# Conditioned low-rank residual layer, shared gated MLP and routed expert MLPs

A Trainium2 kernel in Tile, and a series of changes to it. Each change is traced through the code, then its result is given.

The kernel turns 4096 rows of `x` into transposed fp16 high and low halves, multiplies them by `base_layer` plus twice the identity, and adds a low-rank term per block whose factors `xab` come from `cond` through `w2_piece` and `w2_end`. The result `x2` is kept in `xt` and in DRAM as `x2d`; `scores` feeds a router whose sort in `dispatch` gives every expert whole slots of 128 rows. `shared_blocks` is a generator that runs the shared MLP block by block on TensorE while its caller places loads, low-rank steps and sorting between the yields. Tiles of one tag share a fixed number of slots, PSUM is filled by four `py` banks and one each of `p1`, `p3`, `tr` and `rs`, and tracked reads and writes of each tile order the engines. The expert results are gathered back by `sl`, weighted by `gate` and added to the shared result before the store to `out`.

## The inputs

The reference program's inputs, by name, type and shape:

~~~text
x: float32 [8, 512, 512]
cond_1024: float32 [8, 512]
L0_cond_base_layer: float32 [512, 512]
L0_cond_w1: float32 [512, 512]
L0_cond_b1: float32 [512]
L0_cond_w2: float32 [512, 8192]
L0_cond_b2: float32 [8192]
L0_cond_ln_g: float32 [512]
L0_cond_ln_b: float32 [512]
L1_cond_router_W: float32 [1024, 8]
L1_cond_router_bias: float32 [8]
L1_cond_w1: float32 [512, 1024]
L1_cond_w3: float32 [512, 1024]
L1_cond_w2: float32 [1024, 512]
L1_cond_W1e: float32 [8, 512, 512]
L1_cond_W2e: float32 [8, 512, 512]
~~~

## The kernel

This version passes the check below.

~~~python
from contextlib import ExitStack
import concourse.bass as bass
import concourse.tile as tile
from concourse import mybir
from concourse.masks import make_identity
from concourse._compat import with_exitstack
F32 = mybir.dt.float32
F16 = mybir.dt.float16
I32 = mybir.dt.int32
U32 = mybir.dt.uint32
AF = mybir.ActivationFunctionType
ALU = mybir.AluOpType
AX = mybir.AxisListType
P = 128
D = 512
NB = 8
NT = 32
NE = 8
HS = 1024
RANK = 8
NSLOT = 71
NFULL = 64
WHERE = 8
NST = 5
PRE = (0, 5, 3, 4, 1)
POST = (2, 6, 7)
LN_EPS = 1e-5
SX = 16.0
SBASE = 16.0
SXA = 64.0
SH = 64.0
SW = 1024.0
SZ = 4.0
SG = 0.25
PASSES = ((0, 0), (0, 1), (1, 0))
@with_exitstack
def cond_resid_kernel(
    ctx: ExitStack,
    tc: tile.TileContext,
    x: bass.AP,
    cond: bass.AP,
    base_layer: bass.AP,
    c_w1: bass.AP,
    c_b1: bass.AP,
    c_w2: bass.AP,
    c_b2: bass.AP,
    ln_g: bass.AP,
    ln_b: bass.AP,
    router_W: bass.AP,
    router_bias: bass.AP,
    s_w1: bass.AP,
    s_w3: bass.AP,
    s_w2: bass.AP,
    W1e: bass.AP,
    W2e: bass.AP,
    out: bass.AP,
):
    nc = tc.nc
    PSUM = bass.MemoryType.PSUM
    xf = x.flatten_outer_dims()
    cst = ctx.enter_context(tc.tile_pool(name="cst", bufs=1, side="left"))
    big = ctx.enter_context(tc.tile_pool(name="big", bufs=1, side="left"))
    dram = ctx.enter_context(tc.tile_pool(name="dram", bufs=1, space=bass.MemoryType.DRAM))
    ps = ctx.enter_context(tc.tile_pool(name="ps", bufs=1, space=PSUM))
    x2d = dram.tile([NT * P, 2 * D], F16, name="x2d")
    bd = dram.tile([NB * 4 * P, D], F32, name="bd")
    yd = dram.tile([NSLOT * P, D], F32, name="yd")
    def bank(tag, bufs, name, shape=(P, 512), dtype=F32):
        return ps.tile(list(shape), dtype, tag=tag, bufs=bufs, name=name)
    def split(hi, lo, src, scale, lo_engine=None):
        nc.scalar.activation(hi, src, AF.Copy, scale=scale)
        (lo_engine or nc.vector).scalar_tensor_tensor(lo, src, scale, hi, op0=ALU.mult, op1=ALU.subtract)
    identF = cst.tile([P, P], F32, name="identF")
    make_identity(nc, identF)
    bias8 = cst.tile([P, NE], F32, name="bias8")
    s_all = cst.tile([P, NT, NE], F32, name="s_all")
    r16 = cst.tile([P, 4, 16], F16, name="r16")
    tb = cst.tile([P, NB, NE], F32, name="tb")
    sl = cst.tile([P, 2, NT], U32, name="sl")
    gate = cst.tile([P, 2, NT], F32, name="gate")
    ids = cst.tile([P, NSLOT], U32, name="ids")
    eidx = cst.tile([1, NSLOT + 1], I32, name="eidx")
    xt = big.tile([P, NB, 4, 2, 4, P], F16, name="xt")
    ws1 = big.tile([P, 2, 4, HS], F16, name="ws1")
    ws3 = big.tile([P, 2, 4, HS], F16, name="ws3")
    ws2 = big.tile([P, 2, 8, D], F16, name="ws2")
    wk = ctx.enter_context(tc.tile_pool(name="wk", bufs=1, side="left", reuse_waits="tile"))
    w2e = xt.rearrange("p e t h c m -> p e (t h c m)").rearrange("p e (h c o) -> p e h c o", h=2, c=4)
    room = [w[:, h].rearrange("p c n -> p (c n)")[:, k * 2048 : (k + 1) * 2048] for w in (ws1, ws3) for h in range(2) for k in range(2)]
    w2st, w2hl = room[:NST], [v.rearrange("p (h w) -> p h w", h=2) for v in room[NST:]]
    w2st = [v.bitcast(F32) for v in w2st]
    ws2v = ws2.rearrange("p a f o -> p (a f o)")
    xbp = ws2v[:, 0 : NB * 4 * P].rearrange("p (b c m) -> p b c m", b=NB, c=4)
    y0a = ws2v[:, 4096:8192].bitcast(F32).rearrange("p (t o) -> p t o", t=4)
    def transposed(dst, src):
        nc.sync.dma_start_transpose(dst, src)
    def stile(tag, bufs, name, shape=(P, D), dtype=F32):
        return wk.tile(list(shape), dtype, tag=tag, bufs=bufs, name=name)
    def shared_blocks(blocks):
        prev = None
        def second(lo, hi):
            b, f, a, py, _ = prev
            for t in range(lo, hi):
                for i, (ha, hw) in enumerate(PASSES):
                    nc.tensor.matmul(
                        py[t],
                        a[:, ha, t * P : (t + 1) * P],
                        ws2[:, hw, f, :],
                        start=(f == 0 and i == 0),
                        stop=(f == 7 and i == 2),
                    )
        def finished():
            b, f, _, py, finish = prev
            if f == 7:
                for t in range(4):
                    finish(b, t, py[t])
        py = None
        for b, xsrc, finish in blocks:
            for f in range(8):
                pp = []
                for i, w in enumerate((ws1, ws3)):
                    pp.append(bank(("p1", "p3")[i], 1, f"pp{b}_{f}_{i}"))
                    n = 0
                    for c in range(4):
                        for hw, hx in PASSES:
                            nc.tensor.matmul(
                                pp[i],
                                w[:, hw, c, f * P : (f + 1) * P],
                                xsrc[:, :, hx, c, :],
                                start=(n == 0),
                                stop=(n == 11),
                            )
                            n += 1
                    yield b, f, i
                s = stile("s", 2, f"s{b}_{f}")
                nc.scalar.activation(s, pp[0], AF.Silu, scale=1.0 / SW)
                mark["dve"] = nc.vector.tensor_tensor(s, pp[1], s, op=ALU.mult)
                a = stile("aT", 2, f"a{b}_{f}", (P, 2, D), F16)
                split(a[:, 0, :], a[:, 1, :], s, SG / SW)
                if prev is not None:
                    second(0, 2)
                    yield b, f, 2
                    second(2, 4)
                    finished()
                    yield b, f, 3
                if f == 0:
                    py = [bank("py", 4, f"py{b}_{t}") for t in range(4)]
                prev = (b, f, a, py, finish)
        yield None
        second(0, 4)
        finished()
    mark = {}
    KS = 1.0 / (SG * SW * 3.0)
    spot = cst.tile([P, 1], F32, name="spot")
    def warm_table(func):
        nc.scalar.activation(spot, identF[:, 0:1], func)
    rest = {}
    def preload(b, t):
        if t < 4 and b != PRE[-1]:
            rest[b, t] = wtile("xg", 3, f"rest{b}_{t}", (P, 2 * D), F16)
            r0 = b * 512 + t * P
            nc.sync.dma_start(rest[b, t], x2d[r0 : r0 + P, :])
    def finish_pre(b, t, py):
        r0 = b * 512 + t * P
        acc = stile("fx", 3, f"facc{b}_{t}")
        if b == PRE[-1]:
            if t % 2:
                nc.scalar.activation(acc, py, AF.Copy, scale=KS)
            else:
                nc.vector.tensor_scalar_mul(acc, py, KS)
        else:
            xh = rest.pop((b, t))
            nc.vector.scalar_tensor_tensor(acc, py, KS, xh[:, 0:D], op0=ALU.mult, op1=ALU.add)
            nc.vector.tensor_tensor(acc, acc, xh[:, D : 2 * D], op=ALU.add)
            preload(b, t + 2)
        nc.sync.dma_start(bd[r0 : r0 + P, :], acc)
    with ExitStack() as c12:
        p12 = c12.enter_context(tc.tile_pool(name="p12", bufs=1, side="right", reuse_waits="tile"))
        identH = p12.tile([P, P], F16, name="identH")
        nc.vector.tensor_copy(identH, identF)
        y0r = p12.tile([P, 2, 4, D], F32, name="y0r")
        def y0_of(b, t):
            if b == 0:
                return y0a[:, t, :]
            if b < 3:
                return y0r[:, b - 1, t, :]
            return early(b + 3)[:, t, :]
        b1sb = p12.tile([P, 4], F32, name="b1sb")
        rwsb = p12.tile([P, 8, NE], F32, name="rwsb")
        b2sb = p12.tile([P, 2, 4, RANK], F32, name="b2sb")
        bw = p12.tile([P, 2, 4, D], F16, name="bw")
        def early(b):
            v = xt[:, b].rearrange("p t h c m -> p (t h c m)").bitcast(F32)
            return v.rearrange("p (c o) -> p c o", c=4)
        def base_weights(c):
            st = early(5)[:, c, :]
            nc.sync.dma_start(st, base_layer[c * P : (c + 1) * P, :])
            d = st[:, c * P : (c + 1) * P]
            nc.vector.scalar_tensor_tensor(d, identF, 2.0, d, op0=ALU.mult, op1=ALU.add)
            split(bw[:, 0, c, :], bw[:, 1, c, :], st, SBASE)
        def x_load(b, h):
            xs = p12.tile([P, 2, D], F32, tag="stg", bufs=4, name=f"xs{b}_{h}")
            r0 = b * 512 + h * 256
            nc.sync.dma_start(xs, xf[r0 : r0 + 256, :].rearrange("(t p) c -> p t c", p=P))
            return xs
        def x_turn(b, t, xs):
            pt = bank(("tr", "rs")[t % 2], 1, f"xp{b}_{t}", (P, 4, P))
            for c in range(4):
                nc.tensor.transpose(pt[:, c, :], xs[:, c * P : (c + 1) * P], identF)
            split(xt[:, b, t, 0], xt[:, b, t, 1], pt, SX)
        def x_block(b):
            for h in range(2):
                xs = x_load(b, h)
                for i in range(2):
                    x_turn(b, 2 * h + i, xs[:, i, :])
        def base_mm(po, b, t, stop):
            n = 0
            for c in range(4):
                for hx, hb in PASSES:
                    nc.tensor.matmul(
                        po,
                        xt[:, b, t, hx, c, :],
                        bw[:, hb, c, :],
                        start=(n == 0),
                        stop=(stop and n == 11),
                    )
                    n += 1
        def base_block(b):
            for t in range(4):
                po = bank(("p1", "p3")[t % 2], 1, f"pb{b}_{t}")
                base_mm(po, b, t, True)
                nc.scalar.activation(y0_of(b, t), po, AF.Copy, scale=1.0 / (SX * SBASE))
        ones8 = p12.tile([NB, P], F32, name="ones8")
        nc.vector.memset(ones8, 1.0)
        opening = c12.enter_context(ExitStack())
        opening.enter_context(
            tc.manual_schedule(engines={mybir.EngineType.DVE, mybir.EngineType.Activation})
        )
        cond_sb = p12.tile([NB, D], F32, tag="x2", bufs=2, name="cond_sb")
        gb = w2hl[-1][:NB].rearrange("p h w -> p (h w)").bitcast(F32).rearrange("p (a d) -> p a d", a=2)
        warm_table(AF.Sqrt)
        for t in range(4):
            xs = p12.tile([P, D], F32, tag="stg", bufs=4, name=f"xs0_{t}")
            nc.sync.dma_start(xs, xf[t * P : (t + 1) * P, :])
            base_weights(t)
            if t == 0:
                nc.sync.dma_start(cond_sb, cond)
                nc.sync.dma_start(gb[:, 0, :], ln_g[None, :].to_broadcast([NB, D]))
                nc.sync.dma_start(gb[:, 1, :], ln_b[None, :].to_broadcast([NB, D]))
            x_turn(0, t, xs)
            if t == 2:
                cT = p12.tile([P, 2, 4, NB], F32, name="cT")
                pct = bank("py", 4, "pct", (P, 2, 4, NB))
                for i, src in enumerate((ae, cond_sb)):
                    for c in range(4):
                        nc.tensor.transpose(pct[:, i, c, :], src[:, c * P : (c + 1) * P], identF[:NB, :NB])
                nc.vector.tensor_copy(cT, pct)
            if t == 1:
                stats = p12.tile([NB, 6], F32, name="stats")
                nc.vector.bn_stats(stats, cond_sb)
                mv = p12.tile([NB, 2], F32, name="mv")
                nc.vector.bn_aggr(mv, stats)
                ve = p12.tile([NB, 1], F32, name="ve")
                nc.vector.tensor_scalar_add(ve, mv[:, 1:2], LN_EPS)
                rec = p12.tile([NB, 1], F32, name="rec")
                nc.vector.reciprocal(rec, ve)
                rs0 = p12.tile([NB, 1], F32, name="rs0")
                nc.scalar.activation(rs0, rec, AF.Sqrt)
                warm_table(AF.Gelu)
                tn = p12.tile([NB, 1], F32, name="tn")
                nc.vector.tensor_mul(tn, rs0, rs0)
                nc.vector.tensor_mul(tn, tn, ve)
                nc.vector.tensor_scalar(tn, tn, -0.5, 1.5, op0=ALU.mult, op1=ALU.add)
                rs = p12.tile([NB, 1], F32, name="rs")
                nc.vector.tensor_mul(rs, rs0, tn)
                ae = p12.tile([NB, D], F32, tag="x2", bufs=2, name="ae")
                nc.vector.tensor_scalar(ae, cond_sb, mv[:, 0:1], rs, op0=ALU.subtract, op1=ALU.mult)
                nc.vector.tensor_mul(ae, ae, gb[:, 0, :])
                nc.vector.tensor_add(ae, ae, gb[:, 1, :])
        w1st = early(7)
        for h in range(2):
            nc.sync.dma_start(
                w1st[:, 2 * h : 2 * h + 2, :],
                c_w1[h * 256 : (h + 1) * 256, :].rearrange("(c p) j -> p c j", p=P),
            )
        with nc.allow_non_contiguous_dma(reason="small vectors"):
            nc.sync.dma_start(b1sb, c_b1.rearrange("(c p) -> p c", p=P))
        pht = bank("py", 4, "pht", (P, 4, NB))
        for j in range(4):
            for c in range(4):
                nc.tensor.matmul(
                    pht[:, j, :],
                    w1st[:, c, j * P : (j + 1) * P],
                    cT[:, 0, c, :],
                    start=(c == 0),
                    stop=(c == 3),
                )
        hF = p12.tile([P, 4, NB], F32, name="hF")
        opening.close()
        for j in range(4):
            nc.scalar.activation(hF[:, j, :], pht[:, j, :], AF.Gelu, bias=b1sb[:, j : j + 1])
        h16 = p12.tile([P, 4, 16], F16, name="h16")
        split(h16[:, :, 0:8], h16[:, :, 8:16], hF, SH)
        x_block(1)
        with nc.allow_non_contiguous_dma(reason="small vectors"):
            nc.sync.dma_start(rwsb, router_W.rearrange("(c p) e -> p c e", p=P))
            nc.sync.dma_start(b2sb, c_b2.rearrange("(a c p r) -> p a c r", a=2, p=P, r=RANK))
        nc.sync.dma_start(bias8, router_bias[None, :].to_broadcast([P, NE]))
        split(r16[:, :, 0:8], r16[:, :, 8:16], rwsb[:, 0:4, :], SW)
        ptl = bank("py", 4, "ptl", (NB, NE))
        for c in range(4):
            nc.tensor.matmul(
                ptl, cT[:, 1, c, :], rwsb[:, 4 + c, :], start=(c == 0), stop=(c == 3)
            )
        tl = p12.tile([NB, NE], F32, name="tl")
        nc.vector.tensor_copy(tl, ptl)
        tld = p12.tile([NB, NB, NE], F32, name="tld")
        nc.vector.tensor_tensor(
            tld,
            tl[:, None, :].to_broadcast([NB, NB, NE]),
            identF[:NB, :NB, None].to_broadcast([NB, NB, NE]),
            op=ALU.mult,
        )
        ptb = bank("py", 4, "ptb", (P, NB, NE))
        nc.tensor.matmul(ptb, ones8, tld, start=True, stop=True)
        nc.vector.tensor_copy(tb, ptb)
        pxw = [bank("py", 4, f"pxw{a}", (P, 4, RANK, 16)) for a in range(2)]
        xab = [p12.tile([P, 4 * RANK, NB], F32, tag="sz", bufs=6, name=f"xab{a}") for a in range(2)]
        xap = p12.tile([P, NB, 4, 64], F16, name="xap")
        nc.gpsimd.memset(xap.rearrange("p b c m -> p (b c m)").bitcast(F32), 0.0)
        nc.gpsimd.memset(xbp.rearrange("p b c m -> p (b c m)").bitcast(F32), 0.0)
        zero = xbp.rearrange("p b c m -> p (b c m)").bitcast(F32).rearrange("p (n o) -> p n o", o=D)
        for i in range(NFULL, NSLOT, 4):
            n = min(4, NSLOT - i)
            nc.sync.dma_start(
                yd[i * P : (i + n) * P, :].rearrange("(n p) o -> p n o", p=P), zero[:, :n, :]
            )
        xbt = p12.tile([P, NB, D], F16, name="xbt")
        def w2_piece(n):
            a, ch, kc = n // 16, (n // 4) % 4, n % 4
            st, wh = w2st[n % NST], w2hl[n % (8 - NST)]
            c0 = a * 4096 + ch * 1024
            nc.sync.dma_start(st, c_w2[kc * P : (kc + 1) * P, c0 : c0 + 1024])
            split(wh[:, 0, :], wh[:, 1, :], st, SW)
            for r in range(RANK):
                for hw in range(2):
                    nc.tensor.matmul(
                        pxw[a][:, ch, r, :],
                        wh[:, hw, :].rearrange("p (d r) -> p r d", r=RANK)[:, r, :],
                        h16[:, kc, :],
                        start=(ch == 0 and kc == 0 and r == 0 and hw == 0),
                        stop=(ch == 3 and kc == 3 and r == RANK - 1 and hw == 1),
                        skip_group_check=True,
                    )
        def w2_end(a):
            xr = p12.tile([P, 4 * RANK, NB], F32, tag="x2", bufs=2, name=f"xr{a}")
            nc.vector.tensor_reduce(
                xr, pxw[a].rearrange("p c r (h b) -> p (c r) b h", h=2), AX.X, ALU.add
            )
            nc.vector.scalar_tensor_tensor(
                xab[a],
                xr,
                1.0 / (SH * SW),
                b2sb[:, a].rearrange("p c r -> p (c r)")[:, :, None].to_broadcast([P, 4 * RANK, NB]),
                op0=ALU.mult,
                op1=ALU.add,
            )
            v = xab[a].rearrange("p (c r) b -> p b c r", c=4)
            dst = (xap, xbp)[a]
            hi = dst[:, :, :, 0:8]
            nc.scalar.activation(hi, v, AF.Copy, scale=SXA)
            lo = dst[:, :, :, 8:16] if a == 0 else dst[:, :, :, 16:24]
            for c in range(4):
                nc.vector.scalar_tensor_tensor(
                    lo[:, :, c], v[:, :, c], SXA, hi[:, :, c], op0=ALU.mult, op1=ALU.subtract
                )
            if a == 0:
                for g in (16, 32):
                    nc.vector.tensor_copy(dst[:, :, :, g : g + 16], dst[:, :, :, 0:16])
            else:
                for g in (8, 32, 40):
                    nc.vector.tensor_copy(dst[:, :, :, g : g + 8], hi)
                nc.vector.tensor_copy(dst[:, :, :, 24:32], lo)
                nc.vector.tensor_copy(dst[:, :, :, 64:128], dst[:, :, :, 0:64])
                for b in range(NB):
                    pt = bank(("tr", "rs")[b % 2], 1, f"xbtp{b}", (P, 4, P), F16)
                    for c in range(4):
                        nc.tensor.transpose(pt[:, c, :], xbp[:, b, c, :], identH)
                    nc.vector.tensor_copy(xbt[:, b, :], pt.rearrange("p c o -> p (c o)"))
        szs = {}
        def lowrank_z(b, tag="py", bufs=4):
            pz = bank(tag, bufs, f"pz{b}")
            for c in range(4):
                for hx in range(2):
                    nc.tensor.matmul(
                        pz[64 * hx : 64 * hx + 64, :],
                        xap[:, b, c, :],
                        xt[:, b, :, hx, c, :],
                        start=(c == 0),
                        stop=(c == 3),
                    )
            szs[b] = sz = p12.tile([P, 512], F16, tag="sz", bufs=6, name=f"sz{b}")
            k = SZ / (SX * SXA)
            nc.scalar.activation(sz, pz, AF.Copy, scale=k)
            for lo in (32, 96):
                v = slice(lo, lo + 32)
                nc.vector.scalar_tensor_tensor(
                    sz[v, :], pz[v, :], k, sz[v, :], op0=ALU.mult, op1=ALU.subtract
                )
        for b in range(5):
            if b:
                x_block(b + 1)
            for n in range(8 * b - 1 if b else 0, 8 * b + 7):
                if n < 32:
                    w2_piece(n)
                    if n == 15:
                        w2_end(0)
                    if n == 31:
                        w2_end(1)
            base_block(b)
        lowrank_z(0)
        lowrank_z(5)
        def x2_tile(b, t, fused, tag="tr", po=None):
            if po is None:
                po = bank(tag, 1, f"pl{b}_{t}")
                if fused:
                    base_mm(po, b, t, False)
            nc.tensor.matmul(po, szs[b][:, t * P : (t + 1) * P], xbt[:, b, :], start=not fused, stop=True)
            xh = p12.tile([P, 2, D], F16, tag="x2h", bufs=3, name=f"x2h{b}_{t}")
            if fused:
                split(xh[:, 0, :], xh[:, 1, :], po, 1.0 / (SX * SBASE))
            else:
                x2 = p12.tile([P, D], F32, tag="x2", bufs=2, name=f"x2_{b}_{t}")
                nc.vector.scalar_tensor_tensor(
                    x2, po, 1.0 / (SZ * SXA), y0_of(b, t), op0=ALU.mult, op1=ALU.add
                )
                split(xh[:, 0, :], xh[:, 1, :], x2, 1.0)
            r0 = b * 512 + t * P
            xh = xh.rearrange("p h c -> p (h c)")
            transposed(xt[:, b, t].rearrange("p h c m -> p (h c) m"), xh)
            nc.sync.dma_start(x2d[r0 : r0 + P, :], xh)
        def scores(b, t):
            for c in range(4):
                for hx in range(2):
                    nc.tensor.matmul(
                        prt[:, b, t, :],
                        xt[:, b, t, hx, c, :],
                        r16[:, c, :],
                        start=(c == 0 and hx == 0),
                        stop=(c == 3 and hx == 1),
                    )
            if t == 3:
                lg = s_all[:, 4 * b : 4 * b + 4, :]
                nc.vector.tensor_reduce(
                    lg, prt[:, b].rearrange("p t (h e) -> p t e h", h=2), AX.X, ALU.add
                )
                nc.vector.scalar_tensor_tensor(
                    lg,
                    lg,
                    1.0 / SW,
                    tb[:, b : b + 1, :].to_broadcast([P, 4, NE]),
                    op0=ALU.mult,
                    op1=ALU.add,
                )
        def x_late(b, t):
            xs = p12.tile([P, D], F32, tag="stg", bufs=4, name=f"xs{b}_{t}")
            r0 = b * 512 + t * P
            nc.sync.dma_start(xs, xf[r0 : r0 + P, :])
            xh = p12.tile([P, 2, D], F16, tag="x2h", bufs=3, name=f"xh{b}_{t}")
            split(xh[:, 0, :], xh[:, 1, :], xs, SX)
            transposed(
                xt[:, b, t].rearrange("p h c m -> p (h c) m"), xh.rearrange("p h c -> p (h c)")
            )
        def load_shared(n):
            st = p12.tile([P, 1024], F32, tag="stg", bufs=4, name=f"wst{n}")
            if n < 8:
                w, dst, c = (s_w1, ws1, n) if n < 4 else (s_w3, ws3, n - 4)
                nc.sync.dma_start(st, w[c * P : (c + 1) * P, :])
                split(dst[:, 0, c, :], dst[:, 1, c, :], st, SW)
            else:
                f = 2 * (n - 8)
                sv = st.rearrange("p (f o) -> p f o", f=2)
                nc.sync.dma_start(
                    sv, s_w2[f * P : (f + 2) * P, :].rearrange("(f p) o -> p f o", p=P)
                )
                split(ws2[:, 0, f : f + 2, :], ws2[:, 1, f : f + 2, :], sv, SW)
        pls = [bank("py", 4, f"pl5_{t}") for t in range(2)]
        for t in range(2):
            base_mm(pls[t], 5, t, False)
        ctx.enter_context(tc.manual_schedule(engines={mybir.EngineType.PE}))
        for t in range(4):
            x2_tile(0, t, False, ("tr", "rs", "p1", "p3")[t])
        for n in range(12):
            load_shared(n)
        pls += [bank("py", 4, f"pl5_{t}") for t in range(2, 4)]
        for t in range(2, 4):
            base_mm(pls[t], 5, t, False)
        for t in range(4):
            x2_tile(5, t, True, po=pls[t])
        for b, tag in ((3, "tr"), (4, "rs"), (1, "p3"), (2, "tr")):
            lowrank_z(b, tag, 1)
        prt = bank("rs", 1, "prt", (P, NB, 4, 16))
        steps = []
        for b, fused in ((3, False), (4, False), (1, False), (2, False), (6, True), (7, True)):
            if fused:
                steps.append((lowrank_z, b, "tr", 1))
            steps += [(x2_tile, b, t, fused) for t in range(4)]
        late = [(x_late, b, t) for b in (6, 7) for t in range(4)]
        waiting = [(b, t) for b in (0, 5) for t in range(4)]
        fresh = []
        flow = shared_blocks([(b, xt[:, b], finish_pre) for b in PRE])
        for b, f, place in flow:
            if place == 0 and f > 0 or (f, place) == (0, 1) or f == 7:
                for w in waiting:
                    scores(*w)
                waiting, fresh = fresh, []
            if steps:
                step, *args = steps.pop(0)
                step(*args)
                if step is x2_tile:
                    fresh.append(args[:2])
            if len(steps) <= 17 and late:
                step, *args = late.pop(0)
                step(*args)
            if (f, place) == (7, 3):
                break
        for w in waiting + fresh:
            scores(*w)
    p3 = ctx.enter_context(tc.tile_pool(name="p3", bufs=1, side="right", reuse_waits="tile"))
    w1t = p3.tile([P, NE, 2, 4, D], F16, name="w1t")
    w1v = w1t.rearrange("p e h c o -> p e (h c o)")
    def wtile(tag, bufs, name, shape=(P, D), dtype=F32):
        return p3.tile(list(shape), dtype, tag=tag, bufs=bufs, name=name)
    def dispatch():
        spare = w1v[:, 6:8].rearrange("p e n -> p (e n)")
        A, B = (
            spare[:, n : n + 1024].bitcast(F32).rearrange("p (a n) -> p a n", a=2)
            for n in (5120, 6144)
        )
        C = spare[:, 7168:8192].rearrange("p (a n) -> p a n", a=4)
        made = [0]
        def scratch(n, dtype, c=w1v[:, 3]):
            k = n * (1 if dtype == F16 else 2)
            made[0] += k
            v = c[:, made[0] - k : made[0]]
            return v if dtype == F16 else v.bitcast(dtype)
        iotaI, tokI = scratch(P, I32), scratch(NT, I32)
        iotaF, tokF, iotaH = scratch(P, F32), scratch(NT, F32), scratch(P, F16)
        ones, tri = scratch(P, F16), scratch(P, F16)
        idf = scratch(2 * NT, F32).rearrange("p (t k) -> p t k", k=2)
        d8 = scratch(6 * NE, F32).rearrange("p (i e) -> p i e", e=NE)
        n8 = scratch(NE, I32)
        nc.gpsimd.iota(iotaI, pattern=[[1, P]], base=0, channel_multiplier=0)
        nc.gpsimd.iota(tokI, pattern=[[P, NT]], base=-2048, channel_multiplier=1)
        nc.vector.tensor_copy(iotaF, iotaI)
        nc.vector.tensor_copy(iotaH, iotaI)
        nc.vector.tensor_copy(tokF, tokI)
        nc.vector.memset(ones, 1.0)
        nc.gpsimd.affine_select(
            out=tri,
            in_=ones,
            compare_op=ALU.is_gt,
            fill=0.0,
            base=0,
            pattern=[[1, P]],
            channel_multiplier=-1,
        )
        cn, sc = A[:, 0, :], A[:, 1, :]
        slm, tmp = B[:, 0, :], B[:, 1, :]
        nc.scalar.activation(s_all, s_all, AF.Sigmoid)
        sel = A[:, 0, :].rearrange("p (t e) -> p t e", e=NE)
        nc.vector.tensor_tensor(
            sel, s_all, bias8[:, None, :].to_broadcast([P, NT, NE]), op=ALU.add
        )
        mx = A[:, 1, :].rearrange("p (t e) -> p t e", e=NE)
        ix = B[:, 0, :].rearrange("p (t e) -> p t e", e=NE).bitcast(U32)
        for t in range(NT):
            nc.vector.max(mx[:, t, :], sel[:, t, :])
            nc.vector.max_index(ix[:, t, :], mx[:, t, :], sel[:, t, :])
            if t % 8 == 7:
                yield
        nc.vector.tensor_copy(idf, ix[:, :, 0:2])
        te = lambda a: a.rearrange("p (t e) -> p t e", e=NE)
        et = lambda a: a.rearrange("p (e t) -> p e t", t=NT)
        for k in range(2):
            nc.vector.tensor_tensor(
                te(C[:, k, :]),
                iotaF[:, None, 0:NE].to_broadcast([P, NT, NE]),
                idf[:, :, k : k + 1].to_broadcast([P, NT, NE]),
                op=ALU.is_equal,
            )
        nc.vector.tensor_add(C[:, 2, :], C[:, 0, :], C[:, 1, :])
        for _ in range(4):
            yield
        pd = bank("tr", 1, "pd", (P, 2, 256))
        nc.tensor.matmul(pd[:, 0, :], tri, C[:, 2, :], start=True, stop=True)
        nc.tensor.matmul(pd[:, 1, :], ones, C[:, 2, :], start=True, stop=True)
        nc.vector.tensor_copy(et(cn), te(pd[:, 1, :]).rearrange("p t e -> p e t"))
        nc.vector.tensor_tensor_scan(sc, cn, cn, 0.0, op0=ALU.add, op1=ALU.max)
        yield
        send, ne, nt, tinc, adj = (d8[:, i, :] for i in range(5))
        nc.vector.tensor_copy(send, et(sc)[:, :, NT - 1])
        nc.vector.tensor_copy(ne[:, 0:1], send[:, 0:1])
        nc.vector.tensor_tensor(ne[:, 1:], send[:, 1:], send[:, : NE - 1], op=ALU.subtract)
        nc.vector.tensor_scalar_add(n8, ne, 127.0)
        nc.vector.tensor_single_scalar(n8, n8, 7, op=ALU.logical_shift_right)
        nc.vector.tensor_copy(nt, n8)
        nc.vector.tensor_tensor_scan(tinc, nt, nt, 0.0, op0=ALU.add, op1=ALU.max)
        nc.vector.tensor_tensor(adj, tinc, nt, op=ALU.subtract)
        nc.vector.scalar_tensor_tensor(adj, adj, 128.0, ne, op0=ALU.mult, op1=ALU.add)
        nc.vector.tensor_tensor(adj, adj, send, op=ALU.subtract)
        yield
        nc.vector.tensor_tensor(sc, sc, cn, op=ALU.subtract)
        nc.vector.tensor_tensor(
            et(sc), et(sc), adj[:, :, None].to_broadcast([P, NE, NT]), op=ALU.add
        )
        nc.vector.tensor_tensor(
            te(slm), te(pd[:, 0, :]), et(sc).rearrange("p e t -> p t e"), op=ALU.add
        )
        yield
        E = A.rearrange("p a (n k t) -> p (a n) k t", k=2, t=NT)
        slf, sk = E[:, 0], E[:, 1]
        qrf, den = E[:, 2:4], E[:, 4:6].rearrange("p a b t -> p (a b) t")
        qr = E[:, 6:8].bitcast(U32)
        for k in range(2):
            nc.vector.tensor_tensor(tmp, slm, C[:, k, :], op=ALU.mult)
            nc.vector.tensor_reduce(slf[:, k, :], te(tmp), AX.X, ALU.add)
        yield
        nc.vector.tensor_copy(sl, slf)
        nc.vector.tensor_single_scalar(qr[:, 0], sl, 7, op=ALU.logical_shift_right)
        nc.vector.tensor_single_scalar(qr[:, 1], sl, 127, op=ALU.bitwise_and)
        nc.vector.tensor_copy(qrf, qr)
        cmp = (
            B[0:1].rearrange("p a b -> p (a b)").bitcast(F16)[:, : NSLOT * NE]
        ).rearrange("p (j e) -> p j e", e=NE)
        nc.vector.tensor_tensor(
            cmp,
            iotaF[0:1, 0:NSLOT, None].to_broadcast([1, NSLOT, NE]),
            tinc[0:1, None, :].to_broadcast([1, NSLOT, NE]),
            op=ALU.is_ge,
        )
        ef = C[0:1, 3, :].bitcast(F32)[:, :NSLOT]
        nc.vector.tensor_reduce(ef, cmp, AX.X, ALU.add)
        nc.vector.tensor_scalar_min(eidx[:, :NSLOT], ef, float(NE - 1))
        nc.vector.tensor_copy(eidx[:, NSLOT:], tinc[0:1, NE - 1 : NE])
        yield
        rt = w1v[:, 4:6].rearrange("p e (n m) -> p (e n) m", m=P)
        qt = spare[:, : 2 * NT * NSLOT]
        qt = qt.rearrange("p (n j) -> p n j", j=NSLOT)
        H = NT // 4
        for k in range(2):
            for i in range(4):
                n0, ts = k * NT + i * H, slice(i * H, (i + 1) * H)
                nc.vector.tensor_tensor(
                    rt[:, n0 : n0 + H],
                    iotaH[:, None, :].to_broadcast([P, H, P]),
                    qrf[:, 1, k, ts, None].to_broadcast([P, H, P]),
                    op=ALU.is_equal,
                )
                yield
                q = qt[:, n0 : n0 + H]
                nc.vector.tensor_tensor(
                    q,
                    iotaH[:, None, :NSLOT].to_broadcast([P, H, NSLOT]),
                    qrf[:, 0, k, ts, None].to_broadcast([P, H, NSLOT]),
                    op=ALU.is_equal,
                )
                nc.vector.tensor_tensor(
                    q, q, tokF[:, ts, None].to_broadcast([P, H, NSLOT]), op=ALU.mult
                )
                yield
        for k in range(2):
            nc.vector.tensor_tensor(
                tmp, s_all.rearrange("p t e -> p (t e)"), C[:, k, :], op=ALU.mult
            )
            nc.vector.tensor_reduce(sk[:, k, :], te(tmp), AX.X, ALU.add)
        yield
        nc.vector.tensor_add(den[:, 0], sk[:, 0], sk[:, 1])
        nc.vector.tensor_scalar_add(den[:, 1], den[:, 0], 1e-9)
        nc.vector.reciprocal(den[:, 2], den[:, 1])
        nc.vector.tensor_single_scalar(den[:, 1], den[:, 0], 1e-9, op=ALU.is_gt)
        nc.vector.tensor_scalar(den[:, 3], den[:, 1], -0.5, 0.5, op0=ALU.mult, op1=ALU.add)
        nc.vector.tensor_mul(den[:, 2], den[:, 2], den[:, 1])
        for k in range(2):
            nc.vector.tensor_mul(gate[:, k, :], sk[:, k, :], den[:, 2])
            nc.vector.tensor_add(gate[:, k, :], gate[:, k, :], den[:, 3])
        nc.vector.tensor_scalar_mul(gate, gate, 1.0 / 3.0)
        for _ in range(6):
            yield
        pa = bank("tr", 1, "pa", (P, NSLOT))
        for n in range(2 * NT):
            nc.tensor.matmul(pa, rt[:, n], qt[:, n], start=(n == 0), stop=(n == 2 * NT - 1))
        nc.vector.tensor_scalar_add(ids, pa, 2048.0)
    def load_expert(src, dst, e, c):
        st = wtile("hT", 4, f"est{e}_{c}")
        nc.sync.dma_start(st, src[e, c * P : (c + 1) * P, :])
        split(dst[:, e, 0, c, :], dst[:, e, 1, c, :], st, SW)
    xgs, xts = {}, {}
    def gather(xg, j):
        nc.gpsimd.indirect_dma_start(
            out=xg,
            out_offset=None,
            in_=x2d,
            in_offset=bass.IndirectOffsetOnAxis(ap=ids[:, j : j + 1], axis=0),
        )
    def ex_gather(j):
        xgs[j] = wtile("xg", 3, f"xg{j}", (P, 2 * D), F16)
        gather(xgs[j], j)
    def ex_turn(j, xT):
        xts[j] = xT
        transposed(xT.rearrange("p h c m -> p (h c) m"), xgs.pop(j))
    sort = dispatch()
    loads = [(W1e, w1t, e, c) for e in range(3) for c in range(4)]
    loads += [(W2e, w2e, e, c) for e in POST for c in range(4)]
    tail = [(W1e, w1t, e, c) for e in range(3, NE) for c in range(4)]
    preload(PRE[0], 0)
    preload(PRE[0], 1)
    for at in flow:
        if at is None:
            break
        b, f, place = at
        if (b, f, place) == (PRE[-1], 7, 2):
            warm_table(AF.Gelu)
        if (b, f, place) == (PRE[-1], 6, 3):
            for j in range(2):
                ex_gather(j)
            ex_turn(0, wtile("hT", 4, "xgt0", (P, 2, 4, P), F16))
        if (f, place) == (7, 0):
            for t in range(2):
                preload(b, t)
        if next(sort, 0) == 0:
            loads += tail
            tail = []
        if f == 1 and place == 0 and b != PRE[0]:
            done = PRE[PRE.index(b) - 1]
            loads += [(W2e, w2e, done, c) for c in range(4)]
        if place in (1, 3) and loads:
            load_expert(*loads.pop(0))
    assert not tail
    loads += [(W2e, w2e, PRE[-1], c) for c in range(4)]
    while loads:
        load_expert(*loads.pop(0))
    def ex_mm(po, lhs, w, ev):
        n = 0
        for c in range(4):
            for hx, hw in PASSES:
                nc.tensor.matmul(
                    po,
                    lhs[:, hx, c, :],
                    w[:, bass.ds(ev, 1), hw, c, :].rearrange("p a o -> p (a o)"),
                    start=(n == 0),
                    stop=(n == 11),
                )
                n += 1
    LAG = 2
    hts, evs = {}, {}
    def ex_up(j, po, xT, g, hh, hT):
        evs[j] = nc.tensor.value_load(eidx[0:1, j : j + 1], min_val=0, max_val=NE - 1)
        ex_mm(po, xT, w1t, evs[j])
        nc.scalar.activation(g, po, AF.Gelu, scale=1.0 / SW)
        split(hh[:, 0, :], hh[:, 1, :], g, 1.0)
        transposed(hT.rearrange("p h c m -> p (h c) m"), hh.rearrange("p h c -> p (h c)"))
    def ex_down(i, po, hT, y):
        ex_mm(po, hT, w2e, evs.pop(i))
        nc.scalar.activation(y, po, AF.Copy, scale=1.0 / SW)
        nc.sync.dma_start(yd[i * P : (i + 1) * P, :], y)
    def ex_first(j):
        ph = bank(("p1", "p3")[j % 2], 1, f"ph{j}")
        g = stile("s", 2, f"g{j}")
        hh = stile("fx", 3, f"hh{j}", (P, 2, D), F16)
        hts[j] = wtile("hT", 4, f"ht{j}", (P, 2, 4, P), F16)
        ex_up(j, ph, xts.pop(j), g, hh, hts[j])
    def ex_second(i):
        po = bank("py", 4, f"pe{i}")
        ex_down(i, po, hts.pop(i), stile("s", 2, f"y{i}"))
    def ex_x(j):
        ex_turn(j, stile("aT", 2, f"xgt{j}", (P, 2, 4, P), F16))
    more = nc.values_load(eidx[0:1, NSLOT : NSLOT + 1], min_val=NFULL, max_val=NSLOT)
    def ex_more():
        xg = wtile("xg", 3, "xgm", (P, 2 * D), F16)
        xT = stile("aT", 2, "xtm", (P, 2, 4, P), F16)
        hT = [wtile("hT", 4, f"htm{i}", (P, 2, 4, P), F16) for i in range(2)]
        g = stile("s", 2, "gm")
        hh = stile("fx", 3, "hhm", (P, 2, D), F16)
        y = stile("fx", 3, "ym")
        ph = [bank(t, 1, f"ph{t}m") for t in ("p1", "p3")]
        po = bank("py", 4, "pom")
        def some(lo, hi):
            for j in range(lo, hi + 1):
                if j < hi:
                    gather(xg, j)
                    transposed(xT.rearrange("p h c m -> p (h c) m"), xg)
                    ex_up(j, ph[j % 2], xT, g, hh, hT[j % 2])
                if j > lo:
                    ex_down(j - 1, po, hT[(j - 1) % 2], y)
        with tc.If(more > NFULL):
            some(NFULL, NFULL + 2)
            with tc.If(more > NFULL + 2):
                some(NFULL + 2, NSLOT)
    with tc.manual_schedule(engines={mybir.EngineType.Pool}):
        for j in range(NFULL + LAG):
            if j == WHERE:
                ex_more()
            if j + 2 < NFULL:
                ex_gather(j + 2)
            if j + 1 < NFULL:
                ex_x(j + 1)
            if j < NFULL:
                ex_first(j)
            if j == 0:
                for _ in flow:
                    pass
            if j == NFULL - 1:
                warm_table(AF.Silu)
            if j >= LAG:
                ex_second(j - LAG)
    np_ = len(POST)
    rows = w1v[:, np_:].rearrange("p e n -> p (e n)").bitcast(F32).rearrange(
        "p (n o) -> p n o", o=D
    )
    nrow = [0]
    def row():
        nrow[0] += 1
        return rows[:, 4 + (nrow[0] - 1) % (4 * (NE - np_) - 4), :]
    def fetch(n):
        ys = []
        if n // 4 in POST:
            acc = rows[:, n % 4, :]
        else:
            acc = row()
            nc.sync.dma_start(acc, bd[n * P : (n + 1) * P, :])
        if n // 4 in POST + PRE[-1:]:
            xh = row().bitcast(F16)
            nc.sync.dma_start(xh, x2d[n * P : (n + 1) * P, :])
            if n // 4 in POST:
                nc.gpsimd.tensor_tensor(acc, xh[:, 0:D], xh[:, D : 2 * D], op=ALU.add)
            else:
                nc.gpsimd.tensor_tensor(acc, acc, xh[:, 0:D], op=ALU.add)
                nc.gpsimd.tensor_tensor(acc, acc, xh[:, D : 2 * D], op=ALU.add)
        for k in range(2):
            y = row()
            nc.gpsimd.indirect_dma_start(
                out=y,
                out_offset=None,
                in_=yd,
                in_offset=bass.IndirectOffsetOnAxis(ap=sl[:, k, n : n + 1], axis=0),
            )
            ys.append(y)
        return n, acc, ys
    def add_experts(n, acc, ys):
        with tc.issue_after(mark["dve"].ins):
            for k in range(2):
                nc.vector.scalar_tensor_tensor(
                    acc, ys[k], gate[:, k, n : n + 1], acc, op0=ALU.mult, op1=ALU.add
                )
    def result(n, acc):
        nc.sync.dma_start(out[n * P : (n + 1) * P, :], acc)
    accs = {}
    def finish_post(b, t, py):
        n = b * 4 + t
        acc = accs.pop(n)
        nc.vector.scalar_tensor_tensor(acc, py, KS, acc, op0=ALU.mult, op1=ALU.add)
        result(n, acc)
    for i, b in enumerate(POST):
        for t in range(4):
            r0 = b * 512 + t * P
            transposed(
                w1v[:, i, t * 1024 : (t + 1) * 1024].rearrange("p (i m) -> p i m", m=P),
                x2d[r0 : r0 + P, :],
            )
    pre = [4 * b + t for b in PRE for t in range(4)]
    queue = pre[:6] + [4 * POST[0] + t for t in range(4)] + pre[6:14]
    queue += [4 * POST[1] + t for t in range(4)] + pre[14:]
    queue += [4 * POST[2] + t for t in range(4)]
    turned = [w1v[:, i].rearrange("p (t h c m) -> p t h c m", t=4, h=2, c=4) for i in range(3)]
    fetched = []
    places = 0
    for at in shared_blocks([(b, turned[i], finish_post) for i, b in enumerate(POST)]):
        if at is None:
            continue
        places += 1
        if places % 2 == 0 and queue and (len(queue) > 4 or places > 68):
            fetched.append(fetch(queue.pop(0)))
        if places % 2 == 1 and (len(fetched) > 3 or fetched and not queue):
            n, acc, ys = fetched.pop(0)
            add_experts(n, acc, ys)
            if n // 4 in POST:
                accs[n] = acc
            else:
                result(n, acc)
    assert not queue and not fetched
_INS = [
    "x",
    "cond_1024",
    "L0_cond_base_layer",
    "L0_cond_w1",
    "L0_cond_b1",
    "L0_cond_w2",
    "L0_cond_b2",
    "L0_cond_ln_g",
    "L0_cond_ln_b",
    "L1_cond_router_W",
    "L1_cond_router_bias",
    "L1_cond_w1",
    "L1_cond_w3",
    "L1_cond_w2",
    "L1_cond_W1e",
    "L1_cond_W2e",
]
_OUTS = [((NT * P, D), "float32")]
def kernel(**inputs):
    import numpy as _np
    import concourse.bacc as _bacc
    import concourse.tile as _tile
    from concourse import mybir as _mybir
    from concourse.bass_utils import run_bass_kernel_spmd as _run
    nc = _bacc.Bacc("TRN2", target_bir_lowering=False, num_devices=1)
    arrays, args = {}, []
    for name in _INS:
        a = _np.ascontiguousarray(inputs[name])
        arrays[f"in_{name}_dram"] = a
        args.append(
            nc.dram_tensor(
                f"in_{name}_dram", a.shape, _mybir.dt.from_np(a.dtype), kind="ExternalInput"
            ).ap()
        )
    for i, (shape, dtype) in enumerate(_OUTS):
        dt = _mybir.dt.from_np(_np.dtype(dtype))
        args.append(nc.dram_tensor(f"out_{i}_dram", shape, dt, kind="ExternalOutput").ap())
    with _tile.TileContext(nc) as tc:
        cond_resid_kernel(tc, *args)
    r = _run(nc, [arrays], core_ids=[0])
    return r.results[0]["out_0_dram"].reshape(NB, NT * P // NB, D)
~~~

## The check

Each version is built for the chip and then run in the instruction-level simulator with its race detector on. The run must end, and the outputs must be finite and agree with the reference within bounds. A version can fail by a data race (a PSUM bank conflict among them), a semaphore race, a deadlock, NaN or inf, wrong values, a read of memory that it has not written, or a refusal by the build. The simulator fills memory that was never written with NaN and refuses most reads of bytes that still belong to an earlier tile. Tile gives a tile its slot at its first write; tiles of one tag take their slots in the order in which the code first writes them, while other ready work may be reordered; a deadlock over slots is found when the kernel is built.

## Change 1, to the kernel above

~~~diff
--- before.py
+++ after.py
@@ -358,7 +358,7 @@
                 xr, pxw[a].rearrange("p c r (h b) -> p (c r) b h", h=2), AX.X, ALU.add
             )
             nc.vector.scalar_tensor_tensor(
-                xab[a],
+                xab[a].rearrange("p b m -> p m b"),
                 xr,
                 1.0 / (SH * SW),
                 b2sb[:, a].rearrange("p c r -> p (c r)")[:, :, None].to_broadcast([P, 4 * RANK, NB]),
~~~

The change makes the `scalar_tensor_tensor` in `w2_end` write its result through `xab[a].rearrange("p b m -> p m b")`, while the tile keeps its declared shape. Two things are to be checked: whether the output view has the same shape as `xr` and the broadcast `b2sb` operand, and whether the view `v` reads each value of `xab[a]` at the rank and block under which it was stored.

`xab[a]` is a `[P, 4 * RANK, NB]` tile, so `"p b m -> p m b"` binds b = 32 and m = 8 and gives a `[P, 8, 32]` view with steps 1 and 8. `xr` and the broadcast `b2sb` operand are `[P, 32, 8]`. Both sides cover 256 elements per partition, so the stream has the promised count, but the shapes differ. Stream element k = 8i + j (rank index i, block j) lands at view position (k // 32, k % 32), which is address 8(k % 32) + k // 32 and not k.

`v = xab[a].rearrange("p (c r) b -> p b c r", c=4)` reads address 8(8c + r) + b for block b. That address now holds k = 32b + 8c + r, which is rank index 4b + c of block r. For b = 2, c = 1, r = 3, `v` should give rank index 11 of block 2 and gives rank index 9 of block 3.

`xap` and `xbp` are filled from `v` for both values of a. Every block's low-rank term mixes the factors of other blocks, `x2` is finite but wrong, and the output follows it.

Verdict: it gives wrong values.

Result: the version gave wrong values.

~~~text
output 0 (8, 512, 512): relative error 4.304e-01 (under 2e-2 is asked for); farthest at (2, 173, 265): -127.30424499511719 for 8.050699234008789
~~~

## Change 2, to the kernel above

~~~diff
--- before.py
+++ after.py
@@ -325,7 +325,7 @@
         nc.tensor.matmul(ptb, ones8, tld, start=True, stop=True)
         nc.vector.tensor_copy(tb, ptb)
         pxw = [bank("py", 4, f"pxw{a}", (P, 4, RANK, 16)) for a in range(2)]
-        xab = [p12.tile([P, 4 * RANK, NB], F32, tag="sz", bufs=6, name=f"xab{a}") for a in range(2)]
+        xab = [p12.tile([P, NB, 4 * RANK], F32, tag="sz", bufs=6, name=f"xab{a}") for a in range(2)]
         xap = p12.tile([P, NB, 4, 64], F16, name="xap")
         nc.gpsimd.memset(xap.rearrange("p b c m -> p (b c m)").bitcast(F32), 0.0)
         nc.gpsimd.memset(xbp.rearrange("p b c m -> p (b c m)").bitcast(F32), 0.0)
@@ -358,35 +358,36 @@
                 xr, pxw[a].rearrange("p c r (h b) -> p (c r) b h", h=2), AX.X, ALU.add
             )
             nc.vector.scalar_tensor_tensor(
-                xab[a],
+                xab[a].rearrange("p b m -> p m b"),
                 xr,
                 1.0 / (SH * SW),
                 b2sb[:, a].rearrange("p c r -> p (c r)")[:, :, None].to_broadcast([P, 4 * RANK, NB]),
                 op0=ALU.mult,
                 op1=ALU.add,
             )
-            v = xab[a].rearrange("p (c r) b -> p b c r", c=4)
-            dst = (xap, xbp)[a]
-            hi = dst[:, :, :, 0:8]
-            nc.scalar.activation(hi, v, AF.Copy, scale=SXA)
-            lo = dst[:, :, :, 8:16] if a == 0 else dst[:, :, :, 16:24]
+        def parts(a, dst, bs, lo):
+            v = xab[a][:, bs].rearrange("p b (c r) -> p (b c) r", c=4)
+            d = dst[:, bs].rearrange("p b c m -> p (b c) m")
+            nc.scalar.activation(d[:, :, 0:8], v, AF.Copy, scale=SXA)
+            nc.vector.scalar_tensor_tensor(
+                d[:, :, lo : lo + 8], v, SXA, d[:, :, 0:8], op0=ALU.mult, op1=ALU.subtract
+            )
+            return d
+        def xa_parts():
+            d = parts(0, xap, slice(0, NB), 8)
+            for g in (16, 32):
+                nc.vector.tensor_copy(d[:, :, g : g + 16], d[:, :, 0:16])
+        def xb_parts(bs):
+            d = parts(1, xbp, bs, 16)
+            nc.vector.tensor_copy(d[:, :, 8:16], d[:, :, 0:8])
+            nc.vector.tensor_copy(d[:, :, 24:32], d[:, :, 16:24])
+            nc.vector.tensor_copy(d[:, :, 32:48], d[:, :, 0:16])
+            nc.vector.tensor_copy(d[:, :, 64:112], d[:, :, 0:48])
+        def xb_turn(b, tag):
+            pt = bank(tag, 1, f"xbtp{b}", (P, 4, P), F16)
             for c in range(4):
-                nc.vector.scalar_tensor_tensor(
-                    lo[:, :, c], v[:, :, c], SXA, hi[:, :, c], op0=ALU.mult, op1=ALU.subtract
-                )
-            if a == 0:
-                for g in (16, 32):
-                    nc.vector.tensor_copy(dst[:, :, :, g : g + 16], dst[:, :, :, 0:16])
-            else:
-                for g in (8, 32, 40):
-                    nc.vector.tensor_copy(dst[:, :, :, g : g + 8], hi)
-                nc.vector.tensor_copy(dst[:, :, :, 24:32], lo)
-                nc.vector.tensor_copy(dst[:, :, :, 64:128], dst[:, :, :, 0:64])
-                for b in range(NB):
-                    pt = bank(("tr", "rs")[b % 2], 1, f"xbtp{b}", (P, 4, P), F16)
-                    for c in range(4):
-                        nc.tensor.transpose(pt[:, c, :], xbp[:, b, c, :], identH)
-                    nc.vector.tensor_copy(xbt[:, b, :], pt.rearrange("p c o -> p (c o)"))
+                nc.tensor.transpose(pt[:, c, :], xbp[:, b, c, :], identH)
+            nc.vector.tensor_copy(xbt[:, b, :], pt.rearrange("p c o -> p (c o)"))
         szs = {}
         def lowrank_z(b, tag="py", bufs=4):
             pz = bank(tag, bufs, f"pz{b}")
@@ -415,8 +416,7 @@
                     w2_piece(n)
                     if n == 15:
                         w2_end(0)
-                    if n == 31:
-                        w2_end(1)
+                        xa_parts()
             base_block(b)
         lowrank_z(0)
         lowrank_z(5)
@@ -484,27 +484,46 @@
                     sv, s_w2[f * P : (f + 2) * P, :].rearrange("(f p) o -> p f o", p=P)
                 )
                 split(ws2[:, 0, f : f + 2, :], ws2[:, 1, f : f + 2, :], sv, SW)
-        pls = [bank("py", 4, f"pl5_{t}") for t in range(2)]
-        for t in range(2):
+        def base5(t):
+            pls.append(bank("py", 4, f"pl5_{t}"))
             base_mm(pls[t], 5, t, False)
+        pls = []
         ctx.enter_context(tc.manual_schedule(engines={mybir.EngineType.PE}))
-        for t in range(4):
-            x2_tile(0, t, False, ("tr", "rs", "p1", "p3")[t])
-        for n in range(12):
-            load_shared(n)
-        pls += [bank("py", 4, f"pl5_{t}") for t in range(2, 4)]
-        for t in range(2, 4):
-            base_mm(pls[t], 5, t, False)
-        for t in range(4):
-            x2_tile(5, t, True, po=pls[t])
-        for b, tag in ((3, "tr"), (4, "rs"), (1, "p3"), (2, "tr")):
-            lowrank_z(b, tag, 1)
+        with tc.manual_schedule(
+            engines={mybir.EngineType.DVE, mybir.EngineType.Activation}
+        ):
+            w2_end(1)
+            xb_parts(slice(0, 1))
+            load_shared(0)
+            base5(0)
+            xb_turn(0, "tr")
+            xb_parts(slice(1, NB))
+            for t in range(4):
+                x2_tile(0, t, False, ("tr", "rs", "p1", "p3")[t])
+            base5(1)
+            load_shared(1)
+            load_shared(2)
+            load_shared(3)
+            for i, b in enumerate((5, 3, 4, 1, 2, 6, 7)):
+                xb_turn(b, ("tr", "rs")[i % 2])
+            base5(2)
+            load_shared(4)
+            load_shared(5)
+            base5(3)
+            load_shared(6)
+            load_shared(7)
+            load_shared(8)
+            for t in range(4):
+                x2_tile(5, t, True, po=pls[t])
+            for b, tag in ((3, "tr"), (4, "rs"), (1, "p1"), (2, "tr")):
+                lowrank_z(b, tag, 1)
         prt = bank("rs", 1, "prt", (P, NB, 4, 16))
         steps = []
         for b, fused in ((3, False), (4, False), (1, False), (2, False), (6, True), (7, True)):
             if fused:
                 steps.append((lowrank_z, b, "tr", 1))
             steps += [(x2_tile, b, t, fused) for t in range(4)]
+        pieces = list(range(9, 12))
         late = [(x_late, b, t) for b in (6, 7) for t in range(4)]
         waiting = [(b, t) for b in (0, 5) for t in range(4)]
         fresh = []
@@ -514,6 +533,8 @@
                 for w in waiting:
                     scores(*w)
                 waiting, fresh = fresh, []
+            if pieces:
+                load_shared(pieces.pop(0))
             if steps:
                 step, *args = steps.pop(0)
                 step(*args)
~~~

The change stores `xab` block-major, splits the rest of `w2_end` into `xa_parts`, `xb_parts` and `xb_turn`, and interleaves the last two with `load_shared`, `base5` and `x2_tile` under a manual schedule. Two things are to be checked: whether `load_shared` overwrites `xbp` and `y0a` inside `ws2` only after their last reads, and whether every `py`, `tr`, `rs` and `sz` slot is released by work ahead of its next first write.

`xbp` is elements 0 to 4095 of `ws2v`, and `y0a` is 4096 to 8191. For n ≥ 8, `load_shared(n)` writes `f : f + 2` of both halves with f = 2(n − 8): blocks f and f + 1 of `xbp`, tile n − 8 of `y0a`. The last readers, all eight `xb_turn` calls and the four `x2_tile(0, ...)`, are traced ahead of `load_shared(8)`. Pieces 9 to 11 follow at the first three places of `flow`, before `second` reads any of `ws2`. The tracked edges order each pair.

The PE, DVE and Activation work here keeps the code's order. With `pxw0` released by `w2_end(0)`, `pxw1`, `pz0` and `pz5` hold at most three of the four `py` slots, and `pl5_0` takes the one left; `w2_end(1)` and the readers of `pz0` and `pz5` free three for `pl5_1` to `pl5_3`. Each `tr` or `rs` bank is copied out by lines ahead of that tag's next bank, `prt` included.

In `sz`, `xab0`, `sz0`, `sz5`, `xab1`, `sz3`, `sz4` fill six slots. `sz1`, `sz2`, `sz6` and `sz7` take those freed by `xa_parts`, `xb_parts`, `x2_tile(0, ...)` and `x2_tile(5, ...)`. Every release precedes its need.

Verdict: it passes the check.

Result: the version passed the check.

## Change 3, to the kernel above

~~~diff
--- before.py
+++ after.py
@@ -719,15 +719,13 @@
         if at is None:
             break
         b, f, place = at
-        if (b, f, place) == (PRE[-1], 7, 2):
-            warm_table(AF.Gelu)
         if (b, f, place) == (PRE[-1], 6, 3):
             for j in range(2):
                 ex_gather(j)
             ex_turn(0, wtile("hT", 4, "xgt0", (P, 2, 4, P), F16))
         if (f, place) == (7, 0):
-            for t in range(2):
-                preload(b, t)
+            preload(b, 0)
+            preload(b, 1)
         if next(sort, 0) == 0:
             loads += tail
             tail = []
~~~

The change removes the `warm_table(AF.Gelu)` call near the end of the last `PRE` block and writes the two-step `preload` loop as two calls. Two things are to be checked: whether the Gelu activations in `ex_up` are correct without that earlier write of `spot`, and whether the two calls fill `rest` and take `xg` slots in the order that `finish_pre` and `ex_gather` need.

`warm_table` is one activation that reads `identF[:, 0:1]` and writes `spot`; the Gelu in `ex_up` reads `po` and writes `g`, so it takes no data from `spot`. The Trainium skill, "ScalarE: Activation LUTs", states that a compiler pass puts a table load before every activation that needs one. The Gelu activations therefore find their table without the earlier call, which only moved the load forward in time.

At `(7, 0)` the old loop called `preload(b, 0)` and then `preload(b, 1)`, and the two lines call the same pair in the same order. `finish_pre` pops `(b, 0)`, calls `preload(b, 2)`, pops `(b, 1)` and calls `preload(b, 3)`, so every key is filled before its pop and two `rest` tiles are outstanding among three `xg` slots.

For b = 1, which is `PRE[-1]`, `preload` takes nothing. Block 4, the last user of `rest`, is finished within f = 0 of block 1, ahead of place `(1, 6, 3)`. All three slots are then released by lines ahead of the two `ex_gather` calls, and `ex_gather(2)` takes the third slot.

Verdict: it passes the check.

Result: the version passed the check.

## Change 4, to the kernel above

~~~diff
--- before.py
+++ after.py
@@ -325,7 +325,7 @@
         nc.tensor.matmul(ptb, ones8, tld, start=True, stop=True)
         nc.vector.tensor_copy(tb, ptb)
         pxw = [bank("py", 4, f"pxw{a}", (P, 4, RANK, 16)) for a in range(2)]
-        xab = [p12.tile([P, 4 * RANK, NB], F32, tag="sz", bufs=6, name=f"xab{a}") for a in range(2)]
+        xab = [p12.tile([P, NB, 4 * RANK], F32, tag="sz", bufs=6, name=f"xab{a}") for a in range(2)]
         xap = p12.tile([P, NB, 4, 64], F16, name="xap")
         nc.gpsimd.memset(xap.rearrange("p b c m -> p (b c m)").bitcast(F32), 0.0)
         nc.gpsimd.memset(xbp.rearrange("p b c m -> p (b c m)").bitcast(F32), 0.0)
~~~

The change declares the two `xab` tiles as `[P, NB, 4 * RANK]` instead of `[P, 4 * RANK, NB]` and leaves `w2_end` as it is. Two things are to be checked: whether the `scalar_tensor_tensor` that writes `xab[a]` has an output of the same shape as `xr`, and whether `v`, split with `c=4`, matches the shape and order of `hi` and `lo`.

The output of the `scalar_tensor_tensor` is now `[P, 8, 32]`, while `xr` and the `b2sb` operand are `[P, 32, 8]`. The output and `xr` each hold 256 contiguous elements per partition, so stream element k = 8i + j (rank index i, block j) is still written to address k. The shapes differ, yet the bytes lie as rank-major values.

In `v`, `"p (c r) b -> p b c r"` with c=4 now binds r = 2 and b = 32, so `v` is `[P, 32, 4, 2]` against `hi` of `[P, 8, 4, 8]`. Position (b, c, r) of `hi` is stream element 32b + 8c + r, which `v` takes from address 32r + 4b + c. That address holds rank index 4r + b // 2 of block 4(b % 2) + c. For block 1, chunk 0, rank 0, `hi` receives rank 0 of block 4.

The `lo` loop pairs differently again: `v[:, :, c]` is `[P, 32, 2]` beside `hi[:, :, c]` of `[P, 8, 8]`. At (0, 0, 2) it takes address 1 and subtracts the `hi` of address 64, so `lo` is no residual. `xap` and `xbp` carry foreign factors and `x2` is wrong.

Verdict: it gives wrong values.

Result: the version gave wrong values.

~~~text
output 0 (8, 512, 512): relative error 3.134e-01 (under 2e-2 is asked for); farthest at (1, 312, 196): 41.8924674987793 for -34.351871490478516
~~~

## Change 5, to the kernel above

~~~diff
--- before.py
+++ after.py
@@ -719,14 +719,12 @@
         if at is None:
             break
         b, f, place = at
-        if (b, f, place) == (PRE[-1], 7, 2):
-            warm_table(AF.Gelu)
         if (b, f, place) == (PRE[-1], 6, 3):
             for j in range(2):
                 ex_gather(j)
             ex_turn(0, wtile("hT", 4, "xgt0", (P, 2, 4, P), F16))
         if (f, place) == (7, 0):
-            for t in range(2):
+            for t in range(4 if b == PRE[-1] else 2):
                 preload(b, t)
         if next(sort, 0) == 0:
             loads += tail
~~~

The change removes the `warm_table(AF.Gelu)` call and lets the loop at `(7, 0)` call `preload` for four tiles instead of two when `b` is `PRE[-1]`. Two things are to be checked: whether the calls for `PRE[-1]` leave enough `xg` slots for `ex_gather` to proceed, and whether the Gelu activations in `ex_up` are correct without the removed write of `spot`.

`preload` begins with `if t < 4 and b != PRE[-1]:`, and `PRE[-1]` is 1. The range of four applies only when `b == PRE[-1]`, so all four calls fail the guard: no `wtile("xg", 3, ...)`, no DMA, no entry in `rest`. `finish_pre` matches this, since for that block it scales `py` by `KS` alone and pops nothing. The other blocks keep two calls, with `finish_pre` adding `(b, 2)` and `(b, 3)`.

The `xg` slots are three. Block 4's `rest` tiles are read within f = 0 of block 1, and `xg0` and `xg1` are gathered at `(1, 6, 3)`, ahead of `(1, 7, 0)`. The third slot stays free for `ex_gather(2)` at j = 0, and `xg3` follows once `ex_turn(0, ...)` has read `xg0`. The slots suffice.

The removed call wrote `spot` from `identF[:, 0:1]`; the Gelu in `ex_up` reads `po`. The Trainium skill, "ScalarE: Activation LUTs", says that the table load is placed before each activation that needs one. Its values do not rest on the earlier warm-up.

Verdict: it passes the check.

Result: the version passed the check.

## Change 6, on top of change 2

~~~diff
--- before.py
+++ after.py
@@ -416,7 +416,8 @@
                     w2_piece(n)
                     if n == 15:
                         w2_end(0)
-                        xa_parts()
+                    if n == 31:
+                        w2_end(1)
             base_block(b)
         lowrank_z(0)
         lowrank_z(5)
~~~

The change replaces the call of `xa_parts` after piece 15 with a call of `w2_end(1)` after piece 31, and keeps the later `w2_end(1)` in the manual schedule. Two things are to be checked: whether `xap` holds the parts of `xab[0]` before `lowrank_z` reads it, and whether `pxw[1]` and `xab[1]` are still valid when `w2_end(1)` is called for the second time.

`nc.gpsimd.memset(xap.rearrange("p b c m -> p (b c m)").bitcast(F32), 0.0)` zeroes all of `xap`. In the version it starts from, `w2_end(0)` stops after writing `xab[0]`; the high and low parts reach `xap` through `parts(0, xap, slice(0, NB), 8)` inside `xa_parts`, whose one call is the removed line. When `lowrank_z` reads `xap[:, b, c, :]`, all 64 columns still hold zero, for every block.

`pxw[1]` is complete after piece 31, and both `w2_end(1)` calls only read it. Its `py` slot is held until the second read, while `pz0` and `pz5` fit in the other three slots, one of them freed by `w2_end(0)`. The second call stores the same sums in `xab[1]` again, so `xb_parts` reads correct values. That place holds.

The first place decides. Zero weights make `pz` zero, so `sz` and its subtracted rows are zero. `x2_tile(5, t, True, po=pls[t])` then adds nothing to the base product, and the unfused tiles add nothing to `y0_of(b, t)`. `x2` is finite but lacks its low-rank term in every block, and the router and both MLPs work on wrong rows.

Verdict: it gives wrong values.

Result: the version gave wrong values.

~~~text
output 0 (8, 512, 512): relative error 2.164e-01 (under 2e-2 is asked for); farthest at (5, 451, 129): -21.92121124267578 for -75.79244995117188
~~~

## Change 7, to the kernel above

~~~diff
--- before.py
+++ after.py
@@ -238,7 +238,8 @@
         )
         cond_sb = p12.tile([NB, D], F32, tag="x2", bufs=2, name="cond_sb")
         gb = w2hl[-1][:NB].rearrange("p h w -> p (h w)").bitcast(F32).rearrange("p (a d) -> p a d", a=2)
-        warm_table(AF.Sqrt)
+        warm = p12.tile([NB, 1], F32, name="warm")
+        nc.scalar.activation(warm, ones8[:, 0:1], AF.Sqrt)
         for t in range(4):
             xs = p12.tile([P, D], F32, tag="stg", bufs=4, name=f"xs0_{t}")
             nc.sync.dma_start(xs, xf[t * P : (t + 1) * P, :])
@@ -266,7 +267,7 @@
                 nc.vector.reciprocal(rec, ve)
                 rs0 = p12.tile([NB, 1], F32, name="rs0")
                 nc.scalar.activation(rs0, rec, AF.Sqrt)
-                warm_table(AF.Gelu)
+                nc.scalar.activation(warm, ones8[:, 0:1], AF.Gelu)
                 tn = p12.tile([NB, 1], F32, name="tn")
                 nc.vector.tensor_mul(tn, rs0, rs0)
                 nc.vector.tensor_mul(tn, tn, ve)
~~~

The change replaces the two `warm_table` calls in the opening with activations that read `ones8[:, 0:1]` and write a new `p12` tile, `warm`. Two things are to be checked: whether `ones8` is written before the first of them reads it under the manual schedule of the DVE and Activation engines, and whether `warm` fits in `p12` with both writes ordered and no value depending on them.

`ones8` is a `[NB, P]` tile, and `nc.vector.memset(ones8, 1.0)` stands two lines ahead of the manual schedule that `opening` enters. The memset has no input to wait for. The Sqrt activation reads `ones8[:, 0:1]`, so the tracked read-after-write edge makes the Activation engine wait for the DVE memset. Input and `warm` are both `[NB, 1]`, and 1.0 is a finite argument for Sqrt and for Gelu.

`warm` needs 4 bytes per partition, padded to 32. With it the tiles of `p12` come to 72,000 bytes; `p3`, opened on the same side after `p12` is closed, holds 65,536 + 8,192 + 6,144 = 79,872 bytes beside the same left-hand pools. The space is there.

Both writes of `warm` are Activation instructions, and the tracked write-after-write edge on the tile keeps them in code order. `rs0` is computed from `rec` and `hF` from `pht` and `b1sb`, so neither takes a value from `warm`. The Trainium skill, "ScalarE: Activation LUTs", states that a table load is placed before each activation that needs one, so both functions have their tables.

Verdict: it passes the check.

Result: the version passed the check.
